# A change to a kernel

A Trainium2 kernel in raw Bass. Each change is traced through the code before it is run; then its result is given, and at the end why.

## The inputs

From the reference program:

~~~python
kernel_name = 'mk_pixart_seq_d1_seqx_r4_4d4d7d'
~~~

The reference program's inputs, by name, type and shape:

~~~text
x: float32 [4, 1024, 256]
cond_1024: float32 [4, 256]
ctx_768: float32 [4, 77, 192]
L0_xcond_ln1_w: float32 [256]
L0_xcond_ln1_b: float32 [256]
L0_xcond_g1_w: float32 [256, 256]
L0_xcond_g1_b: float32 [256]
L0_xcond_b1_w: float32 [256, 256]
L0_xcond_b1_b: float32 [256]
L0_xcond_ln2_w: float32 [256]
L0_xcond_ln2_b: float32 [256]
L0_xcond_g2_w: float32 [256, 256]
L0_xcond_g2_b: float32 [256]
L0_xcond_b2_w: float32 [256, 256]
L0_xcond_b2_b: float32 [256]
L0_xcond_sa_wq: float32 [256, 1024]
L0_xcond_sa_wkv: float32 [256, 2048]
L0_xcond_sa_wo: float32 [1024, 256]
L0_xcond_sa_bo: float32 [256]
L0_xcond_ca_lnc_w: float32 [192]
L0_xcond_ca_lnc_b: float32 [192]
L0_xcond_ca_wq: float32 [256, 1024]
L0_xcond_ca_wkv: float32 [192, 2048]
L0_xcond_ca_wo: float32 [1024, 256]
L0_xcond_ca_bo: float32 [256]
L0_xcond_ff_w1: float32 [256, 1024]
L0_xcond_ff_b1: float32 [1024]
L0_xcond_ff_w2: float32 [1024, 256]
L0_xcond_ff_b2: float32 [256]
~~~

## The kernel

This version passes the check below. Parts that the changes do not touch are left out, as marked.

~~~python
from contextlib import ExitStack
import numpy as np
import concourse.bass as bass
from concourse import mybir
F32 = mybir.dt.float32
F16 = mybir.dt.float16
ALU = mybir.AluOpType
ACT = mybir.ActivationFunctionType
AX_X = mybir.AxisListType.X
P = 128
B, N, D = 4, 1024, 256
M, DC = 77, 192
H, DH = 16, 64
MID = H * DH
HID = 4 * D
PAIRS = H // 2
TT = N // P
KD = D // P
KM = MID // P
HALF = N // 2
DH2 = 2 * DH
EPS = 1e-5
WS = 64.0
MS = 64.0
def clear_semaphores(nc, sems):
    nc.all_engine_barrier()
    nc.clear_and_free_semaphores(sems)
    nc.all_engine_barrier()
def prepare(nc, tag, consts, x_src, cond, norm, weights, xT_hi, xT_lo, context=None):
    lnw, lnb, gw, gb, bw, bb = norm
    with ExitStack() as ctx:
        def sb(name, shape, dt=F32):
            return ctx.enter_context(nc.sbuf_tensor(f"{tag}_{name}", shape, dt))
        sems = []
        ctx.callback(clear_semaphores, nc, sems)
# ... lines 36 to 72 stand in the diff
        s_wlo = sem("s_wlo")
# ... lines 74 to 84 stand in the diff
            crow = sb("crow", [M, 2, DC])
            s_c = sem("s_c")
            s_cn = sem("s_cn")
# ... lines 88 to 275 stand in the diff
    return (j >> 3) & (B - 1), bass.ds((j & (PAIRS - 1)) * P, P)
def split_product(pe, out, k_tiles, lhs, rhs, lhs_at, rhs_at, start=True, stop=True):
    terms = [(k, a, b) for k in k_tiles for a, b in ((0, 0), (1, 0), (0, 1))]
    for i, (k, a, b) in enumerate(terms):
        ins = pe.matmul(out, lhs[a][lhs_at(k)], rhs[b][rhs_at(k)], start=(start and i == 0),
                        stop=(stop and i == len(terms) - 1))
    return ins
def output_projection(pe, o_hi, o_lo, wo, ps_y, s_y, s_yr, b, s_ot, parts):
    o, last = (o_hi, o_lo), KM - 1
    def product(t, ks, start, stop):
        ts = slice(t * P, (t + 1) * P)
        return split_product(pe, ps_y[t % 4], ks, o, wo, lambda k: (slice(None), k, ts),
                             lambda k: (slice(None), k, slice(None)), start, stop)
    pe.wait_ge(s_ot, 1 + parts * (KM * b + last))
    for t in range(4):
        product(t, range(last), True, False)
    for t in range(4):
        if t == 0:
            pe.wait_ge(s_ot, 1 + parts * (KM * b + last) + 1)
        product(t, (last,), False, True).then_inc(s_y, 1)
# ... lines 296 to 299 left out
def self_attention(nc, consts, x_src, x_dst, bo, xT, wq, wk, wv, wo):
# ... lines 301 to 305 left out
    with ExitStack() as ctx:
        def sb(name, shape, dt=F32):
            return ctx.enter_context(nc.sbuf_tensor(f"sa_{name}", shape, dt))
        def ps(name, shape):
            return ctx.enter_context(nc.psum_tensor(f"sa_{name}", shape, F32))
        def sem(name):
            return ctx.enter_context(nc.semaphore(f"sa_{name}"))
# ... lines 313 to 327 left out
        xr = sb("xr", [P, TT, D])
        bo_row = sb("bo_row", [P, 1, D])
# ... lines 330 to 334 left out
        ps_turn = [ps(f"ps_turn{i}", [P, HALF]) for i in range(2)]
        ps_y = [ps_s[i // 2][:, i % 2 * HALF:i % 2 * HALF + D] for i in range(4)]
        s_init = sem("s_init")
        s_bo = sem("s_bo")
        s_x = sem("s_x")
        s_xb = sem("s_xb")
# ... lines 341 to 345 left out
        s_hi = sem("s_hi")
        s_lo = sem("s_lo")
# ... lines 348 to 372 left out
        block = ctx.enter_context(nc.Block())
        x_v = x_src.rearrange("b (t p) d -> b p t d", p=P)
        y_v = x_dst.rearrange("b (t p) d -> b p t d", p=P)
        @block.sync
        def _(sp):
# ... lines 378 to 382 left out
            def stack(j, par):
                for i in range(2):
                    sp.wait_ge(s_hi, 2 * j + i + 1)
# ... lines 386 to 390 left out
                    sp.wait_ge(s_lo, 2 * j + i + 1)
                    for x in range(2):
                        dst = (k_hl[DH:P], q_lm[0:DH])[i]
                        sp.dma_start(dst[:, par, x, :], lo[DH * x:DH * x + DH, i, :]).then_inc(s_stack[i], 16)
            sp.dma_start(bo_row[:, 0, :], bo.partition_broadcast(P)).then_inc(s_bo, 16)
# ... lines 396 to 399 left out
            for b in range(B):
                if b >= 1:
                    sp.wait_ge(s_out, 16 * b)
                sp.dma_start(xr[:], x_v[b]).then_inc(s_x, 16)
# ... lines 404 to 415 left out
        @block.gpsimd
        def _(pool):
            def rotate(j, i, table):
                pool.wait_ge(s_swap[i], 32 * j + 32)
                if table == 0:
                    pool.tensor_tensor(raw[:, i, :], raw[:, i, :], ropeC[:, :], ALU.mult).then_inc(s_cos, 1)
                else:
                    pool.tensor_tensor(swp[:, i, :], swp[:, i, :], ropeS[:, :], ALU.mult).then_inc(s_sin, 1)
            def low(j, i):
                pool.wait_ge(s_hi, 2 * j + i + 1)
                pool.wait_ge(s_stack[i], 96 * j)
                pool.tensor_tensor(lo[:, i, :], raw[:, i, :], hi[:, i, :], ALU.subtract).then_inc(s_lo, 1)
            def add_probs(g, kt):
# ... lines 429 to 434 left out
                pool.tensor_tensor(acc[:, 0, :], before, probs[:, kt % 2, 0, :], ALU.add).then_inc(s_acc0, 1)
# ... lines 436 to 448 left out
        def _(pe):
            def project(j, first):
                b, cols = pair_at(j)
# ... lines 452 to 461 left out
            def project_v(j):
                b, cols = pair_at(j)
# ... lines 464 to 487 left out
            def scores(par, x, kt, c):
                cs, ks = slice(c * HALF, (c + 1) * HALF), slice(kt * P, (kt + 1) * P)
                pe.matmul(ps_s[x][:, cs], k_hl[:, par, x, ks], q_hh[:, par, x, cs], start=True, stop=False)
                return pe.matmul(ps_s[x][:, cs], k_h1[:, par, x, ks], q_lm[:, par, x, cs], start=False, stop=True)
            def values(par, kt, c):
                cs = slice(c * HALF, (c + 1) * HALF)
# ... lines 494 to 565 left out
        def _(act):
# ... lines 567 to 713 left out
def project_context(nc, consts, cT, wk, wv, k_hh, k_lo, v_all):
    ropeC, ropeS = consts["ropeC"], consts["ropeS"]
    PH = PAIRS // 2
    with ExitStack() as ctx:
        def sb(name, shape, dt=F32):
            return ctx.enter_context(nc.sbuf_tensor(f"cv_{name}", shape, dt))
        sems = []
        ctx.callback(clear_semaphores, nc, sems)
        def sem(name):
            sems.append(nc.alloc_semaphore(f"cv_{name}"))
            return sems[-1]
# ... lines 725 to 738 left out
        s_hi = sem("s_hi")
        s_lo = sem("s_lo")
        s_stack = sem("s_stack")
        block = ctx.enter_context(nc.Block())
# ... lines 743 to 745 left out
        def _(sp):
            for n in range(2):
                sp.wait_ge(s_k_r, PH * (n + 1))
                sp.dma_start(swp[0:P:2, half(n)], raw[1:P:2, half(n)]).then_inc(s_swap[n], 16)
                sp.dma_start(swp[1:P:2, half(n)], raw[0:P:2, half(n)]).then_inc(s_swap[n], 16)
            for n in range(2):
                sp.wait_ge(s_hi, n + 1)
                for x in range(2):
                    for dst in (k_hh[0:DH], k_hh[DH:P]):
                        sp.dma_start(dst[:, half(n), x], hi[DH * x:DH * x + DH, half(n)]).then_inc(s_stack, 16)
                sp.wait_ge(s_lo, n + 1)
                for x in range(2):
                    sp.dma_start(k_lo[:, half(n), x], lo[DH * x:DH * x + DH, half(n)]).then_inc(s_stack, 16)
            sp.wait_ge(s_stack, 16 * 12)
        @block.tensor
        def _(pe):
            for pair in range(PAIRS):
                split_product(pe, banks[pair][:, 0:B * M].rearrange("p (b m) -> p b m", m=M), range(KD), wk, cT,
                              lambda k: (slice(None), k, slice(pair * P, (pair + 1) * P)),
                              lambda k: (slice(None), slice(None), k, slice(0, M))).then_inc(s_k_w, 1)
            for n in range(2 * B):
                b, cs = n // 2, slice(n % 2 * HALF, (n % 2 + 1) * HALF)
                pe.wait_ge(s_k_r, n + 1)
                split_product(pe, banks[n][0:M, :], range(KD), cT, wv, lambda k: (slice(None), b, k, slice(0, M)),
                              lambda k: (slice(None), k, cs)).then_inc(s_v_w, 1)
        @block.scalar
        def _(act):
            for pair in range(PAIRS):
                act.wait_ge(s_k_w, pair + 1)
                act.activation(raw[:, pair], banks[pair][:, 0:B * M].rearrange("p (b m) -> p b m", m=M), ACT.Copy,
                               scale=1.0 / WS).then_inc(s_k_r, 1)
            for n in range(2 * B):
                act.wait_ge(s_v_w, n + 1)
                act.activation(v_all[:, n // 2, n % 2 * HALF:(n % 2 + 1) * HALF], banks[n][0:M, :], ACT.Copy,
                               scale=1.0 / WS).then_inc(s_v_r, 1)
                if n in (1, 5):
                    i = n // 4
                    act.wait_ge(s_rot, i + 1)
                    act.activation(hi[:, half(i)], rot[:, half(i)], ACT.Copy).then_inc(s_hi, 1)
        @block.vector
        def _(dve):
            def rows(buffer, n):
                return buffer[:, half(n)].rearrange("p a b m -> p (a b) m")
            def table(rope):
                return rope[:, 0:M].rearrange("p (a m) -> p a m", a=1).broadcast_to([P, PH * B, M])
            for n in range(2):
                dve.wait_ge(s_k_r, PH * (n + 1))
                dve.tensor_tensor(rows(rot, n), rows(raw, n), table(ropeC), ALU.mult).then_inc(s_cos, 1)
            for n in range(2):
                dve.wait_ge(s_swap[n], 32)
                dve.tensor_tensor(rows(swp, n), rows(swp, n), table(ropeS), ALU.mult).then_inc(s_sin, 1)
                dve.wait_ge(s_cos, n + 1)
                dve.wait_ge(s_sin, n + 1)
                dve.tensor_tensor(rows(rot, n), rows(rot, n), rows(swp, n), ALU.add).then_inc(s_rot, 1)
            for n in range(2):
                dve.wait_ge(s_hi, n + 1)
                dve.tensor_tensor(rows(lo, n), rows(rot, n), rows(hi, n), ALU.subtract).then_inc(s_lo, 1)
def cross_attention(nc, consts, x_src, x_dst, bo, xT, k_hh, k_lo, v_all, wq, wo):
    ropeC, ropeS = consts["ropeC"], consts["ropeS"]
    with ExitStack() as ctx:
        def sb(name, shape, dt=F32):
            return ctx.enter_context(nc.sbuf_tensor(f"ca_{name}", shape, dt))
        def ps(name, shape):
            return ctx.enter_context(nc.psum_tensor(f"ca_{name}", shape, F32))
        def sem(name):
            return ctx.enter_context(nc.semaphore(f"ca_{name}"))
# ... lines 812 to 818 left out
        ident = sb("ident", [P, P])
# ... lines 820 to 835 left out
        s_x = sem("s_x")
        s_xb = sem("s_xb")
# ... lines 838 to 842 left out
        s_hi = sem("s_hi")
        s_lo = sem("s_lo")
# ... lines 845 to 863 left out
        block = ctx.enter_context(nc.Block())
        x_v = x_src.rearrange("b (t p) d -> b p t d", p=P)
        y_v = x_dst.rearrange("b (t p) d -> b p t d", p=P)
        @block.sync
        def _(sp):
# ... lines 869 to 902 left out
        def _(pool):
            def rotate(j, par, used=None):
                if used is not None:
                    pool.wait_ge(s_lo, used)
                pool.wait_ge(s_q_r, 2 * j + 2)
                pool.tensor_tensor(rot[:, par, :], raw[:, par, :], ropeC[:, :], ALU.mult).then_inc(s_cos, 1)
                pool.wait_ge(s_swap[par], 32 * (j >> 1) + 32)
                pool.tensor_tensor(swp[:, par, :], swp[:, par, :], ropeS[:, :], ALU.mult).then_inc(s_sin, 1)
            def normalise(j, par):
                pool.wait_ge(s_inv, 2 * j + 2)
                pool.tensor_tensor(e[:, par, 1], e[:, par, 1],
                                   inv[:, par, 1, :].rearrange("p (t a) -> p t a", a=1).broadcast_to([P, TT, M]),
                                   ALU.mult).then_inc(s_prob1, 1)
            def pick_values(j, par):
                b, cols = pair_at(j)
                pool.tensor_copy(v_pair[:, par, :], v_all[:, b, cols]).then_inc(s_v, 1)
            rotate(0, 0)
            rotate(1, 1)
            rotate(2, 0, 1)
            pick_values(0, 0)
            with pool.Fori(0, B * PAIRS // 2) as gg:
                for par in range(2):
                    g = gg * 2 + par
                    normalise(g, par)
                    pool.wait_ge(s_pv, 1 + g)
                    pick_values(g + 1, 1 - par)
                    rotate(g + 3, 1 - par, g + 2)
        @block.tensor
        def _(pe):
            def project(j, c):
                b, cols = pair_at(j)
                split_product(pe, ps_turn[c][:, :], range(KD), wq, xT, lambda k: (slice(None), k, cols),
                              lambda k: (slice(None), b, k, slice(c * HALF, (c + 1) * HALF))).then_inc(s_q_w, 1)
# ... lines 936 to 943 left out
            def transposes(par, x):
                for t in range(TT):
                    ins = pe.transpose(ps_pt[0:M, t * P:(t + 1) * P], e[:, par, x, t, :], ident[:, :])
# ... lines 947 to 958 left out
            def values(g, par):
# ... lines 960 to 962 left out
                for c in range(2):
                    for x in range(2):
                        cs = slice(c * HALF, (c + 1) * HALF)
                        ins = pe.matmul(ps_o[DH * x:DH * x + DH, cs], v_pair[:, par, DH * x:DH * x + DH],
                                        pT[:, x, cs], start=True, stop=True)
# ... lines 968 to 996 left out
        @block.scalar
        def _(act):
            def evacuate(j, par, c):
                act.wait_ge(s_q_w, 2 * j + c + 1)
                act.activation(raw[:, par, c * HALF:(c + 1) * HALF], ps_turn[c][:, :], ACT.Copy,
                               scale=1.0 / WS).then_inc(s_q_r, 1)
            def high(j, par):
                act.wait_ge(s_rot, j + 1)
                act.activation(hi[:], rot[:, par, :], ACT.Copy).then_inc(s_hi, 1)
            def exponentials(j, par, x):
                act.wait_ge(s_sc_r, 2 * j + x + 1)
                act.activation(e[:, par, x], e[:, par, x], ACT.Exp, scale=float(DH) ** -0.5).then_inc(s_e, 1)
            def untranspose(g, x):
                act.wait_ge(s_pt_w, 2 * g + x + 1)
                act.activation(pT[:, x, :], ps_pt[0:M, :], ACT.Copy).then_inc(s_pt_r, 1)
# ... lines 1012 to 1016 left out
            act.wait_ge(s_lo, 1)
# ... lines 1018 to 1023 left out
            def split_output(g, p):
                act.wait_ge(s_pv, 1 + g + 1)
                act.activation(o_hi[:, p, :], ps_o[:], ACT.Copy).then_inc(s_ohi, 1)
            def iteration(g, p, par, first=False):
# ... lines 1028 to 1033 left out
                act.wait_ge(s_lo, g + 2)
# ... lines 1035 to 1046 left out
        @block.vector
        def _(dve):
            def rotated(j, par):
                dve.wait_ge(s_sin, j + 1)
                dve.wait_ge(s_cos, j + 1)
                dve.tensor_tensor(rot[:, par, :], rot[:, par, :], swp[:, par, :], ALU.add).then_inc(s_rot, 1)
            def low(j, par):
                dve.wait_ge(s_hi, j + 1)
                dve.tensor_tensor(lo[:], rot[:, par, :], hi[:], ALU.subtract).then_inc(s_lo, 1)
            def shift(j, par, x):
                dve.wait_ge(s_sc_w, 2 * j + x + 1)
                dve.reduce_max(mx[:, x, :], ps_sc[:, :, 0:M], AX_X).then_inc(s_mx, 1)
                dve.wait_ge(s_mx, 2 * j + x + 1)
                dve.tensor_tensor(e[:, par, x], ps_sc[:, :, 0:M],
                                  mx[:, x, :].rearrange("p (t a) -> p t a", a=1).broadcast_to([P, TT, M]),
                                  ALU.subtract).then_inc(s_sc_r, 1)
            def totals(j, par, x):
# ... lines 1064 to 1066 left out
                dve.reciprocal(inv[:, par, x, :], total[:, x, :]).then_inc(s_inv, 1)
                if x == 0:
                    dve.wait_ge(s_inv, 2 * j + 1)
                    dve.tensor_tensor(e[:, par, 0], e[:, par, 0],
                                      inv[:, par, 0, :].rearrange("p (t a) -> p t a", a=1).broadcast_to([P, TT, M]),
                                      ALU.mult).then_inc(s_prob0, 1)
            dve.sem_inc(s_ot, 1)
            dve.sem_inc(s_yr, 1)
            for j in range(2):
                rotated(j, j)
                if j == 1:
                    dve.wait_ge(s_stack[0], 64)
                low(j, j)
            shift(0, 0, 0)
            shift(0, 0, 1)
            totals(0, 0, 0)
            dve.wait_ge(s_bo, 16)
            def split_output(g, p):
                dve.wait_ge(s_ohi, g + 1)
                dve.tensor_tensor(o_lo[:, p, :], ps_o[:], o_hi[:, p, :], ALU.subtract).then_inc(s_ot, 1)
            def iteration(g, p, par, first=False):
                shift(g + 1, 1 - par, 0)
                rotated(g + 2, par)
                totals(g, par, 1)
                if not first:
# ... lines 1092 to 1099 stand in the diff
                iteration(b * PAIRS, 0, 0, first=True)
                with dve.Fori(0, PAIRS // 2 - 1) as pp:
                    iteration(b * PAIRS + pp * 2 + 1, pp * 2 + 1, 1)
                    iteration(b * PAIRS + pp * 2 + 2, pp * 2 + 2, 0)
                iteration(b * PAIRS + PAIRS - 1, PAIRS - 1, 1)
                split_output(b * PAIRS + PAIRS - 1, PAIRS - 1)
                dve.wait_ge(s_xb, b + 1)
                for t in range(TT):
                    dve.wait_ge(s_y, TT * b + t + 1)
                    dve.scalar_tensor_tensor(out=xr[:, t, :], in0=ps_y[t % 4], scalar=1.0 / WS, in1=xr[:, t, :],
                                             op0=ALU.mult, op1=ALU.add).then_inc(s_yr, 1)
def feed_forward(nc, tag, x_src, x_dst, b1, b2, xT, w1, w2):
    with ExitStack() as ctx:
        def sb(name, shape, dt=F32):
            return ctx.enter_context(nc.sbuf_tensor(f"{tag}_{name}", shape, dt))
        def sem(name):
            return ctx.enter_context(nc.semaphore(f"{tag}_{name}"))
        hid = sb("hid", [P, 2, N])
        h_hi = sb("h_hi", [P, KM, N], F16)
        h_lo = sb("h_lo", [P, KM, N], F16)
        xr = sb("xr", [P, 2, TT, D])
        b1_col = sb("b1_col", [P, KM])
        b2_row = sb("b2_row", [P, 1, D])
        ps_h = [ctx.enter_context(nc.psum_tensor(f"{tag}_ps_h{i}", [P, N], F32)) for i in range(2)]
        ps_y = [ctx.enter_context(nc.psum_tensor(f"{tag}_ps_y{i}", [P, HALF], F32)) for i in range(4)]
        s_b = sem("s_b")
        s_x = [sem("s_x0"), sem("s_x1")]
        s_xb = sem("s_xb")
        s_h = sem("s_h")
        s_g = sem("s_g")
        s_hi = sem("s_hi")
        s_lo = sem("s_lo")
# ... lines 1132 to 1134 left out
        block = ctx.enter_context(nc.Block())
        x_v = x_src.rearrange("b (t p) d -> b p t d", p=P)
        y_v = x_dst.rearrange("b (t p) d -> b p t d", p=P)
        @block.sync
        def _(sp):
            sp.dma_start(b1_col[:], b1.rearrange("(k p) -> p k", p=P),
                         allow_slow_non_contiguous=True).then_inc(s_b, 16)
            sp.dma_start(b2_row[:, 0, :], b2.partition_broadcast(P)).then_inc(s_b, 16)
            sp.dma_start(xr[:, 0], x_v[0]).then_inc(s_x[0], 16)
            for b in range(B):
                if b + 1 < B:
                    if b >= 1:
                        sp.wait_ge(s_out, 16 * b)
                    sp.dma_start(xr[:, 1 - b % 2], x_v[b + 1]).then_inc(s_x[1 - b % 2], 16)
                sp.wait_ge(s_yr, 1 + TT * b + TT)
                sp.dma_start(y_v[b], xr[:, b % 2]).then_inc(s_out, 16)
            sp.wait_ge(s_out, 16 * B)
        @block.tensor
        def _(pe):
            with pe.Fori(0, B) as b:
                for m in range(KM):
                    n = KM * b + m
                    if m >= 2:
                        pe.wait_ge(s_g, 1 + n - 1)
                    else:
                        pe.wait_ge(s_g, 1 + KM * b)
                    for c in range(2):
                        cs, ms = slice(c * HALF, (c + 1) * HALF), slice(m * P, (m + 1) * P)
                        ins = split_product(pe, ps_h[m % 2][:, cs], range(KD), w1, xT, lambda k, ms=ms: (slice(None), k, ms),
                                            lambda k, cs=cs: (slice(None), b, k, cs))
                    ins.then_inc(s_h, 1)
                pe.wait_ge(s_yr, 1 + TT * b)
                output_projection(pe, h_hi, h_lo, w2, [t[:, 0:D] for t in ps_y], s_y, s_yr, b, s_lo, 1)
        @block.scalar
        def _(act):
            act.sem_inc(s_g, 1)
            act.wait_ge(s_b, 32)
            with act.Fori(0, B) as b:
                for m in range(KM):
                    act.wait_ge(s_h, KM * b + m + 1)
                    if m >= 2:
                        act.wait_ge(s_lo, 1 + KM * b + m - 1)
                    act.activation(hid[:, m % 2, :], ps_h[m % 2][:, :], ACT.Gelu, bias=b1_col[:, m:m + 1],
                                   scale=1.0 / WS).then_inc(s_g, 1)
        @block.vector
        def _(dve):
            dve.sem_inc(s_yr, 1)
            dve.sem_inc(s_lo, 1)
            dve.wait_ge(s_b, 32)
            with dve.Fori(0, B // 2) as bb:
                for par in range(2):
                    b = bb * 2 + par
                    dve.wait_ge(s_x[par], 16 * bb + 16)
                    dve.tensor_tensor(xr[:, par], xr[:, par], b2_row[:].broadcast_to([P, TT, D]),
                                      ALU.add).then_inc(s_xb, 1)
                    for m in range(KM):
                        n = KM * b + m + 1
                        dve.wait_ge(s_g, 1 + n)
                        dve.tensor_copy(h_hi[:, m, :], hid[:, m % 2, :]).then_inc(s_hi, 1)
                        dve.wait_ge(s_hi, n)
                        dve.tensor_tensor(h_lo[:, m, :], hid[:, m % 2, :], h_hi[:, m, :],
                                          ALU.subtract).then_inc(s_lo, 1)
                    dve.wait_ge(s_xb, b + 1)
                    for t in range(TT):
                        dve.wait_ge(s_y, TT * b + t + 1)
                        dve.scalar_tensor_tensor(out=xr[:, par, t, :], in0=ps_y[t % 4][:, 0:D], scalar=1.0 / WS,
                                                 in1=xr[:, par, t, :], op0=ALU.mult, op1=ALU.add).then_inc(s_yr, 1)
def load_constants(nc, consts, cosines, sines):
    with ExitStack() as ctx:
        ident = ctx.enter_context(nc.sbuf_tensor("const_ident", [P, P], F32))
        s_load = ctx.enter_context(nc.semaphore("const_load"))
        s_made = ctx.enter_context(nc.semaphore("const_made"))
        block = ctx.enter_context(nc.Block())
        @block.sync
        def _(sp):
            sp.dma_start(ident[:], consts["identity"]).then_inc(s_load, 16)
            sp.dma_start(consts["ropeC"][:], cosines).then_inc(s_load, 16)
            sp.dma_start(consts["ropeS"][:], sines).then_inc(s_load, 16)
            sp.wait_ge(s_load, 48)
        @block.vector
        def _(dve):
            dve.memset(consts["ones32"][:], 1.0).then_inc(s_made, 1)
            dve.wait_ge(s_load, 48)
            dve.tensor_copy(consts["ident16"][:], ident[:]).then_inc(s_made, 1)
def program(nc, a, identity, cosines, sines, out):
    with ExitStack() as top:
        def keep(name, shape, dt=F32):
            return top.enter_context(nc.sbuf_tensor(name, shape, dt))
        consts = {"identity": identity, "ident16": keep("ident16", [P, P], F16),
                  "ropeC": keep("ropeC", [P, N]), "ropeS": keep("ropeS", [P, N]), "ones32": keep("ones32", [P, DH])}
        x1 = nc.dram_tensor("x_after_self", (B, N, D), F32, kind="Internal").ap()
        x2 = nc.dram_tensor("x_after_cross", (B, N, D), F32, kind="Internal").ap()
        xT = (keep("xT_hi", [P, B, KD, N], F16), keep("xT_lo", [P, B, KD, N], F16))
        load_constants(nc, consts, cosines, sines)
        def units(src, pair, width):
            hi, lo = pair
            rows = src.shape[0]
            if width == N:
                return [(src[k * P:min(rows, (k + 1) * P), :], hi[:, k, :], lo[:, k, :]) for k in range(-(-rows // P))]
            n = N // width
            return [(src[k * P:(k + n) * P, :].rearrange("(k p) n -> p k n", p=P),
                     hi[:, k:k + n, :].rearrange("p k n -> p (k n)"), lo[:, k:k + n, :].rearrange("p k n -> p (k n)"))
                    for k in range(0, rows // P, n)]
        def split_pair(ctx, name, k, width):
            return tuple(ctx.enter_context(nc.sbuf_tensor(f"{name}_{part}", [P, k, width], F16)) for part in ("hi", "lo"))
        norm1 = [a[n] for n in ("ln1_w", "ln1_b", "g1_w", "g1_b", "b1_w", "b1_b")]
        norm2 = [a[n] for n in ("ln2_w", "ln2_b", "g2_w", "g2_b", "b2_w", "b2_b")]
        for tag, src in (("sa", a["x"]), ("ca", x1)):
            with ExitStack() as ctx:
                wq, wo = split_pair(ctx, f"{tag}_wq", KD, MID), split_pair(ctx, f"{tag}_wo", KM, D)
# ... lines 1245 to 1251 left out
                else:
                    cT = tuple(ctx.enter_context(nc.sbuf_tensor(f"cT_{part}", [P, B, KD, M], F16))
                               for part in ("hi", "lo"))
                    prepare(nc, "cap", consts, src, a["cond_1024"], norm1, pieces, *xT,
                            context=(a["ctx_768"], a["ca_lnc_w"], a["ca_lnc_b"], *cT))
# ... lines 1257 to 1267 left out
def rope_tables():
    inv = (np.float32(1.0) / np.float32(10000.0) ** (np.arange(0, DH, 2, dtype=np.float32) / np.float32(DH)))
    ang = inv.astype(np.float32)[:, None] * np.arange(N, dtype=np.float32)[None, :]
    rows = np.arange(P) % DH // 2
# ... lines 1272 to 1287 left out
~~~

## The check

Each version is built for the chip and then run in the instruction-level simulator with its race detector on. The run must end, and the outputs must be finite and agree with the reference within bounds. A version can fail by a data race, a semaphore race, a deadlock, NaN or inf, wrong values, a read of memory that it has not written, or a refusal by the build. The simulator fills memory that was never written with NaN and refuses most reads of bytes that still belong to an earlier tile. The race detector takes semaphore waits and drains, with what follows from them, as order. Queue order serves between TensorE's matmuls and transposes, except in the row-tile case below; on another engine it does not order a compute instruction's write after an earlier compute instruction's read, whatever the distance. It also counts as data races, when nothing orders them, two engines on one PSUM bank and 32-partition quadrant, reads included; two matmuls from different row tiles of one tiling mode into one bank and quadrant; and two Pool instructions in which different Q7 cores both read or both write the same 16 partitions, the cores being counted from each operand's start partition. A wait on an engine's compute instruction covers its earlier compute instructions. Most reads of SBUF or PSUM bytes last written under another tensor's name are refused, padding included.

## Change 1, to the kernel above

~~~diff
--- before.py
+++ after.py
@@ -36,37 +36,30 @@
         def sem(name):
             sems.append(nc.alloc_semaphore(f"{tag}_{name}"))
             return sems[-1]
-        short = [n for n, w in enumerate(weights) if w[0].shape[0] < P]
-        units = weights
-        staged = sb("staged", [P, len(units), N])
+        staged = sb("staged", [P, len(weights), N])
         xs = sb("xs", [P, B, TT, D])
-        xh = sb("xh", [P, 2, TT, D])
-        rows = sb("rows", [P, 4, D])
+        xn = sb("xn", [P, 4, HALF])
+        cols = sb("cols", [P, 4, KD])
         condT = sb("condT", [P, KD, B])
-        cond_wide = sb("cond_wide", [P, KD, B, P])
         gates = sb("gates", [P, 2, KD, D])
-        ones = sb("ones", [P, P])
         ident = sb("ident", [P, P])
-        gam = sb("gam", [P, B, D])
-        bet = sb("bet", [P, B, D])
-        tmp = sb("tmp", [P, B, 2, D])
-        tiles = B * TT
-        cols = tiles + (B if context is not None else 0)
-        stats = sb("stats", [P, cols, 6])
-        mv = sb("mv", [P, cols, 2])
-        var = sb("var", [P, cols])
-        root = sb("root", [P, cols])
-        rstd = sb("rstd", [P, cols])
-        newton = sb("newton", [P, cols])
-        ps_gate = [ctx.enter_context(nc.psum_tensor(f"{tag}_gate{i}", [P, 2, D], F32)) for i in range(4)]
+        tmp = sb("tmp", [P, 2, KD, B])
+        gam = sb("gam", [P, KD, B])
+        bet = sb("bet", [P, KD, B])
+        groups = B + (context is not None)
+        stats = sb("stats", [P, groups, TT, 6])
+        mv = sb("mv", [P, groups, TT, 2])
+        var = sb("var", [P, groups, TT])
+        root = sb("root", [P, groups, TT])
+        rstd = sb("rstd", [P, groups, TT])
+        newton = sb("newton", [P, groups, TT])
+        shift = sb("shift", [P, B, TT])
+        ps_gate = ctx.enter_context(nc.psum_tensor(f"{tag}_gate", [P, 2, KD, B], F32))
         ps_t = [ctx.enter_context(nc.psum_tensor(f"{tag}_t{i}", [P, HALF], F32)) for i in range(4)]
         s_ident = sem("s_ident")
         s_par = sem("s_par")
         s_w = sem("s_w")
         s_x = [sem(f"s_x{b}") for b in range(B)]
-        s_ones = sem("s_ones")
-        s_zero = sem("s_zero")
-        s_wide = sem("s_wide")
         s_gate = sem("s_gate")
         s_tab = sem("s_tab")
         s_whi = sem("s_whi")
@@ -74,11 +67,13 @@
         s_stat = sem("s_stat")
         s_root = sem("s_root")
         s_xc = sem("s_xc")
+        s_tr = sem("s_tr")
         s_xn = sem("s_xn")
-        s_xb = sem("s_xb")
-        s_tr = sem("s_tr")
         s_hi = sem("s_hi")
         s_lo = sem("s_lo")
+        VARIANCE, STEPS = 3, 8
+        order = [0, 1, 2, B, 3] if context is not None else [0, 1, 2, 3]
+        first_w = [0, 0] + [len(weights) * n // (B - 1) for n in range(1, B)]
         if context is not None:
             c_src, c_w, c_b, cT_hi, cT_lo = context
             cs = sb("cs", [M, B, DC])
@@ -88,188 +83,197 @@
             s_ct = sem("s_ct")
             s_chi = sem("s_chi")
             s_clo = sem("s_clo")
-            c_parts = [(k, (P, DC - P)[k], ps_gate[k].rearrange("p a d -> p (a d)")[0:(P, DC - P)[k], 0:B * M])
-                       for k in range(2)]
+            ps_c = [ctx.enter_context(nc.psum_tensor(f"{tag}_c{k}", [P, HALF], F32)) for k in range(2)]
+            c_parts = [(k, rows, ps_c[k][0:rows, 0:B * M]) for k, rows in enumerate((P, DC - P))]
         block = ctx.enter_context(nc.Block())
         @block.sync
         def _(sp):
             x_v = x_src.rearrange("b (t p) d -> b p t d", p=P)
+            sp.dma_start(xs[:, 0], x_v[0]).then_inc(s_x[0], 16)
             sp.dma_start(ident[:], consts["identity"]).then_inc(s_ident, 16)
-            sp.dma_start(xs[:, 0], x_v[0]).then_inc(s_x[0], 16)
             for k in range(KD):
                 sp.dma_start(condT[:, k, :], cond[:, k * P:(k + 1) * P].rearrange("b p -> p b"),
                              allow_slow_non_contiguous=True).then_inc(s_par, 16)
             for i, w in enumerate((gw, bw)):
                 sp.dma_start(gates[:, i], w.rearrange("(k p) n -> p k n", p=P)).then_inc(s_par, 16)
             for i, v in enumerate((lnw, lnb, gb, bb)):
-                sp.dma_start(rows[:, i, :], v.partition_broadcast(P)).then_inc(s_par, 16)
+                sp.dma_start(cols[:, i, :], v.rearrange("(k p) -> p k", p=P),
+                             allow_slow_non_contiguous=True).then_inc(s_par, 16)
             for b in range(1, B):
                 sp.dma_start(xs[:, b], x_v[b]).then_inc(s_x[b], 16)
             if context is not None:
                 sp.dma_start(cs[:], c_src.rearrange("b m d -> m b d")).then_inc(s_c, 16)
                 sp.dma_start(crow[:, 0, :], c_w.partition_broadcast(M)).then_inc(s_c, 16)
                 sp.dma_start(crow[:, 1, :], c_b.partition_broadcast(M)).then_inc(s_c, 16)
-            if short:
-                sp.wait_ge(s_zero, 1)
-            for n, (src, _, _) in enumerate(units):
+            for n, (src, _, _) in enumerate(weights):
                 dst = staged[0:src.shape[0], n, :]
                 if len(src.shape) == 3:
                     dst = dst.rearrange("p (a b) -> p a b", b=src.shape[2])
                 sp.dma_start(dst, src).then_inc(s_w, 16)
         @block.gpsimd
         def _(pool):
-            if context is not None:
-                pool.memset(mv[:, tiles:cols, :], 1.0)
-            pool.memset(ones[:], 1.0).then_inc(s_ones, 1)
-            for n in short:
-                ins = pool.memset(staged[:, n, :], 0.0)
-            if short:
-                ins.then_inc(s_zero, 1)
-            pool.wait_ge(s_tab, 5 * B)
-            for b in range(B):
-                pool.wait_ge(s_xn, b + 1)
-                pool.tensor_tensor(xh[:, b % 2], xh[:, b % 2], bet[:, b:b + 1, :].broadcast_to([P, TT, D]),
-                                   ALU.add).then_inc(s_xb, 1)
-        @block.scalar
-        def _(act):
-            act.wait_ge(s_stat, 3)
-            act.activation(root[:], var[:], ACT.Sqrt).then_inc(s_root, 1)
-            act.wait_ge(s_w, 16 * len(units))
-            for n in range(len(units)):
-                if context is not None and n == len(units) // 2:
-                    for k, rows_k, src in c_parts:
-                        act.wait_ge(s_ct, k + 1)
-                        act.activation(cT_hi[0:rows_k, :, k, :], src.rearrange("p (b m) -> p b m", m=M),
-                                       ACT.Copy).then_inc(s_chi, 1)
-                act.activation(units[n][1], staged[:, n, :], ACT.Copy, scale=WS).then_inc(s_whi, 1)
             for b in range(B):
                 for n in range(4):
                     k, h = n // 2, n % 2
-                    act.wait_ge(s_tr, 4 * b + n + 1)
-                    act.activation(xT_hi[:, b, k, h * HALF:(h + 1) * HALF], ps_t[n][:, :],
-                                   ACT.Copy).then_inc(s_hi, 1)
+                    pool.wait_ge(s_hi, 4 * b + n + 1)
+                    pool.tensor_tensor(xT_lo[:, b, k, h * HALF:(h + 1) * HALF], xn[:, n, :],
+                                       xT_hi[:, b, k, h * HALF:(h + 1) * HALF], ALU.subtract).then_inc(s_lo, 1)
+        @block.scalar
+        def _(act):
+            def deviations(i):
+                rows, tiles = (P, TT) if order[i] < B else (M, B)
+                at = (slice(0, rows), order[i], slice(0, tiles))
+                act.wait_ge(s_stat, STEPS * i + VARIANCE)
+                act.activation(root[at], var[at], ACT.Sqrt).then_inc(s_root, 1)
+            def normalise(b):
+                act.wait_ge(s_stat, STEPS * (order.index(b) + 1))
+                for t in range(TT):
+                    ins = act.activation(xs[:, b, t, :], xs[:, b, t, :], ACT.Identity, bias=shift[:, b, t:t + 1],
+                                         scale=rstd[:, b, t:t + 1])
+                ins.then_inc(s_xc, 1)
+            deviations(0)
+            normalise(0)
+            for b in range(B):
+                if b + 1 < B:
+                    deviations(order.index(b + 1))
+                    normalise(b + 1)
+                if context is not None and b == 1:
+                    deviations(order.index(B))
+                if context is not None and b == 2:
+                    for k, rows, src in c_parts:
+                        act.wait_ge(s_ct, k + 1)
+                        act.activation(cT_hi[0:rows, :, k, :], src.rearrange("p (b m) -> p b m", m=M),
+                                       ACT.Copy).then_inc(s_chi, 1)
+                for n in range(4):
+                    k, h = n // 2, n % 2
+                    act.wait_ge(s_xn, 4 * b + n + 1)
+                    act.activation(xT_hi[:, b, k, h * HALF:(h + 1) * HALF], xn[:, n, :], ACT.Copy).then_inc(s_hi, 1)
+                if b == 1:
+                    act.wait_ge(s_w, 16 * len(weights))
+                for src, w_hi, _, n in ((*w, n) for n, w in enumerate(weights) if first_w[b] <= n < first_w[b + 1]):
+                    rows = min(P, src.shape[0])
+                    act.activation(w_hi[0:rows], staged[0:rows, n, :], ACT.Copy, scale=WS).then_inc(s_whi, 1)
         @block.tensor
         def _(pe):
+            pe.wait_ge(s_par, 16 * 8)
+            for i in range(2):
+                for m in range(KD):
+                    for k in range(KD):
+                        ins = pe.matmul(ps_gate[:, i, m, :], gates[:, i, k, m * P:(m + 1) * P], condT[:, k, :],
+                                        start=(k == 0), stop=(k == KD - 1))
+            ins.then_inc(s_gate, 1)
             pe.wait_ge(s_ident, 16)
-            if context is not None:
-                pe.wait_ge(s_cn, 3)
-                for k, rows_k, dst in c_parts:
-                    for b in range(B):
-                        ins = pe.transpose(dst[:, b * M:(b + 1) * M], cs[:, b, k * P:k * P + rows_k], ident[0:M, 0:M])
-                    ins.then_inc(s_ct, 1)
-                pe.wait_ge(s_clo, 2)
-            pe.wait_ge(s_par, 16 * 8)
-            pe.wait_ge(s_wide, 1)
             for b in range(B):
-                for i in range(2):
-                    for k in range(KD):
-                        ins = pe.matmul(ps_gate[b][:, i, :], cond_wide[:, k, b, :], gates[:, i, k, :],
-                                        start=(k == 0), stop=(k == KD - 1))
-                ins.then_inc(s_gate, 1)
-            for b in range(B):
-                pe.wait_ge(s_xb, b + 1)
+                pe.wait_ge(s_xc, b + 1)
                 for n in range(4):
                     k, h = n // 2, n % 2
                     if b >= 1:
-                        pe.wait_ge(s_lo, 4 * (b - 1) + n + 1)
+                        pe.wait_ge(s_xn, 4 * (b - 1) + n + 1)
                     for q in range(4):
-                        ins = pe.transpose(ps_t[n][:, q * P:(q + 1) * P], xh[:, b % 2, 4 * h + q, k * P:(k + 1) * P],
+                        ins = pe.transpose(ps_t[n][:, q * P:(q + 1) * P], xs[:, b, 4 * h + q, k * P:(k + 1) * P],
                                            ident[:, :])
                     ins.then_inc(s_tr, 1)
+                if context is not None and b == 2:
+                    pe.wait_ge(s_cn, 3)
+                    for k, rows, dst in c_parts:
+                        for c in range(B):
+                            ins = pe.transpose(dst[:, c * M:(c + 1) * M], cs[:, c, k * P:k * P + rows], ident[0:M, 0:M])
+                        ins.then_inc(s_ct, 1)
         @block.vector
         def _(dve):
+            def variances(i, source, tiles, rows):
+                group = order[i]
+                for t in range(tiles):
+                    ins = dve.bn_stats(stats[0:rows, group, t, :], source[:, t, :])
+                ins.then_inc(s_stat, 1)
+                dve.wait_ge(s_stat, STEPS * i + 1)
+                for t in range(tiles):
+                    ins = dve.bn_aggr(mv[0:rows, group, t, :], stats[0:rows, group, t, :])
+                ins.then_inc(s_stat, 1)
+                dve.wait_ge(s_stat, STEPS * i + 2)
+                dve.tensor_scalar(var[0:rows, group, 0:tiles], mv[0:rows, group, 0:tiles, 1], EPS, None,
+                                  ALU.add).then_inc(s_stat, 1)
+            def reciprocals(i, tiles, rows):
+                group = order[i]
+                at = (slice(0, rows), group, slice(0, tiles))
+                dve.wait_ge(s_root, i + 1)
+                dve.reciprocal(rstd[at], root[at]).then_inc(s_stat, 1)
+                dve.wait_ge(s_stat, STEPS * i + 4)
+                dve.tensor_tensor(newton[at], rstd[at], rstd[at], ALU.mult).then_inc(s_stat, 1)
+                dve.wait_ge(s_stat, STEPS * i + 5)
+                dve.scalar_tensor_tensor(out=newton[at], in0=newton[at], scalar=-0.5, in1=var[at], op0=ALU.mult,
+                                         op1=ALU.mult).then_inc(s_stat, 1)
+                dve.wait_ge(s_stat, STEPS * i + 6)
+                ins = dve.scalar_tensor_tensor(out=rstd[at], in0=newton[at], scalar=1.5, in1=rstd[at], op0=ALU.add,
+                                               op1=ALU.mult)
+                if group == B:
+                    ins.then_inc(s_stat, 2)
+                    return
+                ins.then_inc(s_stat, 1)
+                dve.wait_ge(s_stat, STEPS * i + 7)
+                dve.scalar_tensor_tensor(out=shift[:, group, :], in0=mv[:, group, :, 0], scalar=-1.0, in1=rstd[at],
+                                         op0=ALU.mult, op1=ALU.mult).then_inc(s_stat, 1)
+            def tables():
+                def wide(i, n):
+                    return cols[:, i:i + n, :].rearrange("p i (k a) -> p (i k) a", a=1).broadcast_to([P, n * KD, B])
+                dve.wait_ge(s_gate, 1)
+                dve.tensor_tensor(tmp.rearrange("p i k b -> p (i k) b"), ps_gate.rearrange("p i k b -> p (i k) b"),
+                                  wide(2, 2), ALU.add).then_inc(s_tab, 1)
+                dve.wait_ge(s_tab, 1)
+                for i, dst in enumerate((gam, bet)):
+                    dve.scalar_tensor_tensor(out=dst[:], in0=tmp[:, 0], scalar=1.0, in1=wide(i, 1), op0=ALU.add,
+                                             op1=ALU.mult).then_inc(s_tab, 1)
+                dve.wait_ge(s_tab, 3)
+                dve.tensor_tensor(bet[:], bet[:], tmp[:, 1], ALU.add).then_inc(s_tab, 1)
+                dve.wait_ge(s_tab, 4)
+            def context_norm():
+                dve.wait_ge(s_c, 48)
+                variances(order.index(B), cs, B, M)
+                reciprocals(order.index(B), B, M)
+                dve.wait_ge(s_stat, STEPS * (order.index(B) + 1))
+                for b in range(B):
+                    ins = dve.tensor_scalar(cs[:, b, :], cs[:, b, :], mv[0:M, B, b, 0:1], rstd[0:M, B, b:b + 1],
+                                            ALU.subtract, ALU.mult)
+                ins.then_inc(s_cn, 1)
+                for i, op in enumerate((ALU.mult, ALU.add)):
+                    dve.wait_ge(s_cn, i + 1)
+                    dve.tensor_tensor(cs[:], cs[:], crow[:, i:i + 1, :].broadcast_to([M, B, DC]), op).then_inc(s_cn, 1)
             if context is not None:
                 dve.memset(cT_hi[DC - P:P, :, 1, :], 0.0)
                 dve.memset(cT_lo[DC - P:P, :, 1, :], 0.0)
-            dve.wait_ge(s_par, 16 * 8)
-            dve.wait_ge(s_ones, 1)
-            for k in range(KD):
-                for b in range(B):
-                    ins = dve.tensor_scalar(cond_wide[:, k, b, :], ones[:, :], condT[:, k, b:b + 1], None, ALU.mult)
-            ins.then_inc(s_wide, 1)
+            for n, (src, w_hi, w_lo) in enumerate(weights):
+                if src.shape[0] < P:
+                    dve.memset(w_hi[src.shape[0]:P], 0.0)
+                    dve.memset(w_lo[src.shape[0]:P], 0.0)
+            dve.wait_ge(s_x[0], 16)
+            variances(0, xs[:, 0], TT, P)
+            reciprocals(0, TT, P)
             for b in range(B):
-                dve.wait_ge(s_x[b], 16)
-                for t in range(TT):
-                    ins = dve.bn_stats(stats[:, b * TT + t, :], xs[:, b, t, :])
-            if context is not None:
-                dve.wait_ge(s_c, 48)
-                for b in range(B):
-                    ins = dve.bn_stats(stats[0:M, tiles + b, :], cs[:, b, :])
-            ins.then_inc(s_stat, 1)
-            dve.wait_ge(s_stat, 1)
-            for n in range(cols):
-                rows_n = P if n < tiles else M
-                ins = dve.bn_aggr(mv[0:rows_n, n, :], stats[0:rows_n, n, :])
-            ins.then_inc(s_stat, 1)
-            dve.wait_ge(s_stat, 2)
-            dve.tensor_scalar(var[:], mv[:, :, 1], EPS, None, ALU.add).then_inc(s_stat, 1)
-            dve.wait_ge(s_root, 1)
-            dve.reciprocal(rstd[:], root[:]).then_inc(s_stat, 1)
-            dve.wait_ge(s_stat, 4)
-            dve.tensor_tensor(newton[:], rstd[:], rstd[:], ALU.mult).then_inc(s_stat, 1)
-            dve.wait_ge(s_stat, 5)
-            dve.scalar_tensor_tensor(out=newton[:], in0=newton[:], scalar=-0.5, in1=var[:], op0=ALU.mult,
-                                     op1=ALU.mult).then_inc(s_stat, 1)
-            dve.wait_ge(s_stat, 6)
-            dve.scalar_tensor_tensor(out=rstd[:], in0=newton[:], scalar=1.5, in1=rstd[:], op0=ALU.add,
-                                     op1=ALU.mult).then_inc(s_stat, 1)
-            dve.wait_ge(s_stat, 7)
-            if context is not None:
-                for b in range(B):
-                    n = tiles + b
-                    ins = dve.tensor_scalar(cs[:, b, :], cs[:, b, :], mv[0:M, n, 0:1], rstd[0:M, n:n + 1],
-                                            ALU.subtract, ALU.mult)
-                ins.then_inc(s_cn, 1)
-                dve.wait_ge(s_cn, 1)
-                dve.tensor_tensor(cs[:], cs[:], crow[:, 0:1, :].broadcast_to([M, B, DC]), ALU.mult).then_inc(s_cn, 1)
-                dve.wait_ge(s_cn, 2)
-                dve.tensor_tensor(cs[:], cs[:], crow[:, 1:2, :].broadcast_to([M, B, DC]), ALU.add).then_inc(s_cn, 1)
-            def tokens(b):
-                if b >= 2:
-                    dve.wait_ge(s_tr, 4 * (b - 1))
-                for t in range(TT):
-                    n = b * TT + t
-                    ins = dve.tensor_scalar(xh[:, b % 2, t, :], xs[:, b, t, :], mv[:, n, 0:1], rstd[:, n:n + 1],
-                                            ALU.subtract, ALU.mult)
-                ins.then_inc(s_xc, 1)
-                dve.wait_ge(s_xc, b + 1)
+                if b + 1 < B:
+                    dve.wait_ge(s_x[b + 1], 16)
+                    variances(order.index(b + 1), xs[:, b + 1], TT, P)
+                    reciprocals(order.index(b + 1), TT, P)
                 if b == 0:
-                    dve.wait_ge(s_tab, 5 * B)
-                dve.tensor_tensor(xh[:, b % 2], xh[:, b % 2], gam[:, b:b + 1, :].broadcast_to([P, TT, D]),
-                                  ALU.mult).then_inc(s_xn, 1)
-            def tokens_lo(b):
+                    tables()
+                if context is not None and b == 1:
+                    context_norm()
                 for n in range(4):
-                    k, h = n // 2, n % 2
-                    dve.wait_ge(s_hi, 4 * b + n + 1)
-                    dve.tensor_tensor(xT_lo[:, b, k, h * HALF:(h + 1) * HALF], ps_t[n][:, :],
-                                      xT_hi[:, b, k, h * HALF:(h + 1) * HALF], ALU.subtract).then_inc(s_lo, 1)
-            if context is not None:
-                for k, rows_k, src in c_parts:
-                    dve.wait_ge(s_chi, k + 1)
-                    dve.tensor_tensor(cT_lo[0:rows_k, :, k, :], src.rearrange("p (b m) -> p b m", m=M),
-                                      cT_hi[0:rows_k, :, k, :], ALU.subtract).then_inc(s_clo, 1)
-            for b in range(B):
-                dve.wait_ge(s_gate, b + 1)
-                for i in range(2):
-                    dve.tensor_tensor(tmp[:, b, i, :], ps_gate[b][:, i, :], rows[:, 2 + i, :], ALU.add).then_inc(s_tab, 1)
-            for b in range(B):
-                dve.wait_ge(s_tab, 2 * b + 2)
-                for i, dst in enumerate((gam, bet)):
-                    dve.scalar_tensor_tensor(out=dst[:, b, :], in0=tmp[:, b, 0, :], scalar=1.0, in1=rows[:, i, :],
-                                             op0=ALU.add, op1=ALU.mult).then_inc(s_tab, 1)
-            for b in range(B):
-                dve.wait_ge(s_tab, 2 * B + 2 * b + 2)
-                dve.tensor_tensor(bet[:, b, :], bet[:, b, :], tmp[:, b, 1, :], ALU.add).then_inc(s_tab, 1)
-            for b in range(B):
-                tokens(b)
-                for n in range(b * len(units) // B, (b + 1) * len(units) // B):
+                    dve.wait_ge(s_tr, 4 * b + n + 1)
+                    if b >= 1:
+                        dve.wait_ge(s_lo, 4 * (b - 1) + n + 1)
+                    dve.tensor_scalar(xn[:, n, :], ps_t[n][:, :], gam[:, n // 2, b:b + 1], bet[:, n // 2, b:b + 1],
+                                      ALU.mult, ALU.add).then_inc(s_xn, 1)
+                if context is not None and b == 2:
+                    for k, rows, src in c_parts:
+                        dve.wait_ge(s_chi, k + 1)
+                        dve.tensor_tensor(cT_lo[0:rows, :, k, :], src.rearrange("p (b m) -> p b m", m=M),
+                                          cT_hi[0:rows, :, k, :], ALU.subtract).then_inc(s_clo, 1)
+                for n in range(first_w[b], first_w[b + 1]):
+                    src, w_hi, w_lo = weights[n]
+                    rows = min(P, src.shape[0])
                     dve.wait_ge(s_whi, n + 1)
-                    _, w_hi, w_lo = units[n]
-                    dve.scalar_tensor_tensor(out=w_lo, in0=staged[:, n, :], scalar=WS, in1=w_hi, op0=ALU.mult,
-                                             op1=ALU.subtract).then_inc(s_wlo, 1)
-                if b >= 1:
-                    tokens_lo(b - 1)
-            tokens_lo(B - 1)
+                    dve.scalar_tensor_tensor(out=w_lo[0:rows], in0=staged[0:rows, n, :], scalar=WS,
+                                             in1=w_hi[0:rows], op0=ALU.mult, op1=ALU.subtract).then_inc(s_wlo, 1)
 def pair_at(j):
     if isinstance(j, int):
         return j // PAIRS % B, bass.ds(j % PAIRS * P, P)
@@ -1092,8 +1096,8 @@
                     split_output(g - 1, p - 1)
                 dve.wait_ge(s_stack[1 - par], 64 * (((g + 1) >> 1) + 1))
                 low(g + 2, par)
+                shift(g + 1, 1 - par, 1)
                 totals(g + 1, 1 - par, 0)
-                shift(g + 1, 1 - par, 1)
             with dve.Fori(0, B) as b:
                 dve.wait_ge(s_x, 16 * b + 16)
                 dve.tensor_tensor(xr[:], xr[:], bo_row[:].broadcast_to([P, TT, D]), ALU.add).then_inc(s_xb, 1)
~~~

### Trace

1. Hunks in order.
 - Buffers: `xh`, `rows`, `cond_wide`, `ones` and the wide `gam`/`bet` go. `xn [P,4,HALF]`, `cols [P,4,KD]`, `shift` and per-group `stats/mv/var/root/rstd/newton` arrive. `ps_gate` becomes one tensor of 16 fp32 per partition; `ps_t` stays at four banks.
 - Semaphores: `s_ones`, `s_zero`, `s_wide`, `s_xb` go. `VARIANCE, STEPS = 3, 8`, `order` and `first_w` arrive.
 - Context: `ps_c`, two PSUM tensors of HALF columns.
 - sync: `xs[:,0]` loads first, `cols` loads as columns, the zero wait goes.
 - gpsimd: now computes `xT_lo = xn - xT_hi`.
 - scalar: Sqrt per group, normalisation in place on `xs`, `xT_hi` from `xn`, weight highs.
 - tensor: gate matmuls with batch in the free dimension, transposes of `xs`, context transposes at b = 2.
 - vector: per-group statistics, tables, context norm, `xn`, weight lows.
 - cross_attention: `totals(g + 1, 1 - par, 0)` and `shift(g + 1, 1 - par, 1)` swap places.

2. PSUM space. `ps_gate` is 2*2*4*4 = 64 bytes, and each `ps_t` and `ps_c` is 2 KiB. With context the sum is 64 + 4*2048 + 2*2048 = 12,352 bytes, within 16 KiB. If the gate is packed at 64 bytes without bank rounding, `ps_t` starts at byte 64 and each 512-column tensor would straddle two banks. A transpose writes only 128 columns, yet one slice would then cross a bank end. The base allocation `ps_y[t % 4]`, banks and halves were all whole banks, so no printed line tells whether the allocator pads. Can the question be closed? The Trainium skill's PSUM page limits a matmul output to one bank; the allocator's rounding is not printed. It is unknown builder behaviour and the verdict cannot rest on it.

3. SBUF. `xh` (16 KiB), `rows` (4), `cond_wide` (4), `gam`/`bet` (8) and `tmp` (8) disappear, while `xn` adds 8 KiB. `staged` keeps its size. The footprint falls.

4. Statistics counts. For group index i, `variances` gives 3 increments: totals 8i+1, 8i+2, 8i+3. `reciprocals` gives +4, +5, +6, +7, and `shift` gives +8; the context group gives 2 at the last step, also 8. `act.wait_ge(s_stat, STEPS*i + VARIANCE)` needs 8i+3, and the Sqrt increments `s_root` to i+1. The order of DVE: batch 0 (i=0), batch 1 (i=1), at b=1 batch 2 (i=2), then `context_norm` with i=3, at b=2 batch 3 with i=4. `order = [0,1,2,B,3]` agrees. Scalar: `deviations(0)`, then b=0 batch 1, b=1 batch 2 and the context, b=2 batch 3. It agrees too. All `s_stat` increments are on DVE, each followed by a wait or in queue order. Could 8i+1 be met by an unfinished earlier instruction? Except after the context group, whose 32 is waited for, `variances(i+1)` follows an increment to 8(i+1) not waited for, but the engine queue is strict FIFO and only DVE increments, so values are reached in order.

5. Are reads after writes on DVE covered? `bn_aggr` waits 8i+1, `var` 8i+2. `reciprocals` waits on `s_root`, which follows Sqrt, which waited 8i+3. `newton` in `scalar_tensor_tensor` reads `var`, complete. The last step reads `newton` after 8i+6, and `shift` reads `rstd` after 8i+7. `mv[:, group, :, 0]` is old. In `context_norm` the wait `STEPS*(3+1)` = 32 is reached by the increment of 2. The context `rstd` write overwrites what `newton[at]` read; that is waited.
 - WAR: `rstd[at]` written by step 7 after `newton` read it at step 5; the wait of 8i+6 covers it.

6. Normalise on scalar: `func(scale*in + bias)` with `bias=shift[:, b, t]` = -mean*rstd and scale `rstd`: (x - mean)*rstd, correct. `s_stat >= 8*(index+1)` covers DVE's `bn_stats` reads of `xs`, so the in-place write is ordered; the data load is transitively covered through DVE's `s_x` wait. Each tile t is read and written by one instruction. The `[P,1]` scale operand is legal on ScalarE.

7. Transposes and `xn`. PE waits `s_xc >= b+1`, then writes `ps_t[n]`; for b>=1 it waits `s_xn >= 4(b-1)+n+1`, the DVE read of that bank. DVE waits `s_tr >= 4b+n+1`, and for b>=1 `s_lo >= 4(b-1)+n+1`, the Pool read of `xn[:, n]`. The scalar read of `xn[:, n]` came before `s_hi`, which Pool waited for, so it is covered. PE writes bank `ps_t[n]` while DVE reads `ps_t[n-1]`: different banks. Only DVE reads `ps_t`; Pool reads `xn` and `xT_hi`, both SBUF, so no PSUM operand reaches Pool. Pool's two reads in different queues start at partition 0, so each core keeps its own partitions.

8. Gate matmul: `lhsT = gates[:, i, k, m*P:...]` is [128 k, 128], moving `condT[:, k, :]` is [128, 4], out [128, 4] = gate column m. Groups in one bank run one after another: each start clears bits over the bank, but earlier groups are finished and data stays. Correct. fp32 operands and the `s_par` count: KD 2 + 2 + 4 = 8 DMAs, 128. `tables` waits `s_gate`, which DVE alone reads; PE then writes `ps_t`, other tensors. `ident` is waited at 16.

9. Tables. `tmp` = gate + `cols[2:4]`, i.e. gb and bb. `wide(2,2)` gives `[P, 4, B]`: (i k) merges because i step is KD. `gam = (tmp0+1)*lnw`, `bet = (tmp0+1)*lnb`, then + tmp1. `wide(i,1)` is [P, 2, B] against `dst[:]` [P, KD, B]. Counts 1, 3, 4 match. `cols` loads are covered through `s_gate`, since PE waited 128. The `xn` affine uses `gam[:, n//2, b:b+1]`, matching k and column partitions. Two pointer scalars are both fp32. The final wait of 4 covers DVE's own read.

10. Deadlock walk. DVE b=0: variances and reciprocals for batch 1 need `deviations(1)`; scalar reaches it after `normalise(0)`, which needs `s_stat` 8, earlier on DVE. Then `tables`, then `xn` b=0 needs `s_tr`, which needs `s_xc` 1. Scalar does `normalise(1)` at 16, then waits `s_xn`. At b=1 scalar waits `s_stat` 19, reached by DVE after its b=0 work, whose weight range `first_w[0:2]` is `[0,0]`, so empty. DVE needs `s_root` 3; scalar after b=0's hi. Scalar `normalise(2)` at 24, `deviations(3)` at 27 from `context_norm`. DVE then does `xn` b=1 and weights up to `len//3`, waiting `s_whi`. Scalar emits `s_whi` after `s_xn` 8. `first_w` for b=1: indices 1 and 2 give 0 and L/3. No cycle.

11. b=2. Scalar: `deviations(4)` needs 35, then `normalise(3)`, then waits `s_ct`. PE runs the context transposes after batch 2's transposes, which need `s_xn` 5..8, all done in DVE's b=1. `s_cn` 3 came in b=1. So `s_ct` arrives. Scalar then waits `s_xn` 9; DVE waits `s_tr` 9 and does not wait `s_chi` until after `xn`. `s_chi` comes before. For b=3, `first_w[3]..first_w[4]` is 2L/3..L; the list has 2 + 3 = 5 entries, indices 0 to 4. Good. PE b=3 needs `s_xc` 4. No cycle.
 - Scalar and DVE both read `ps_c`: DVE waits `s_chi` k+1. While DVE reads `ps_c[0]`, scalar may read `ps_c[1]`: different banks. PE writing `ps_c[1]` while scalar reads `ps_c[0]`: different banks.

12. Padding. Short sources zero `w_hi[rows:P]` and `w_lo[rows:P]` on DVE; scalar writes `w_hi[0:rows]` and DVE `w_lo[0:rows]`, disjoint. For 3-D sources `src.shape[0]` is P. A short weight has 64 rows, from DC = 192, so memsets start at 64, legal. `cT_hi[DC-P:P,:,1,:]` starts at 64 also. Nothing reads `staged` unwritten rows. The `var` Sqrt for the context uses `[0:M, B, 0:B]`, written, so no unwritten read.

13. Context `cs` normalise: `tensor_scalar` reads `mv` and `rstd` after 32; `cs` was read by `bn_stats`, complete. `s_cn` 1, 2, 3 match PE's wait of 3.

14. Cross-attention swap. New DVE order per iteration ends `shift(g+1, 1-par, 1)`, then `totals(g+1, 1-par, 0)`, where before `totals` came first. `totals(j, par, 0)` contains lines left out but ends with `s_inv` and `s_prob0`. Does scalar or PE need `s_prob0` before it produces `s_sc_w` 2(g+1)+2 that `shift(...,1)` awaits? `ps_sc` is a single tensor; PE's second scores wait on `s_sc_r`, given by `shift(g+1, ·, 0)` at the iteration's start. The prologue already runs `shift(0,0,0)`, `shift(0,0,1)`, `totals(0,0,0)` in this order. PE's loop body in lines 968 to 996 is left out. If PE transposes probabilities of g+1 before the second scores, a cycle would exist; but PE's transposes of g+1 belong to the next iteration, since the printed `values(g, par)` and `v_pair` serve g. No printed line shows such a dependence. Counts `s_mx`, `s_sc_r` and `s_inv` are per kind and monotone, so swapping does not change their order.

15. Dtypes and legality. `ACT.Identity` with pointer bias and scale is supported. Pool `tensor_tensor` from fp32 and fp16 into fp16 is ordinary. The transposes write fp32 from fp32. `xT_hi` from `xn` by Copy; `bn_stats` on `xs` with 256 columns is as before. The `cols` DMA is `[P, KD]` with single-element runs and the flag set, 16 DMA increments each.

16. Precision and range: normalising before transposing and applying gam after gives the same affine; `xT_lo` is the residual of the fp32 `xn`. Values match to rounding. `s_w` wait of 16*L is full; only DMA completion totals are awaited (`s_par` 128, `s_c` 48), so no partial count is used.

17. Weighing. The riskiest new access is the reuse of `xn[:, n]` by DVE against the scalar and Pool reads; `dve.wait_ge(s_lo, 4 * (b - 1) + n + 1)` closes it, with Pool's `s_hi` wait covering scalar. The remaining doubts are the PSUM placement after a 64-byte `ps_gate` and the left-out PE lines around the swap; neither printed code shows a failure. The forecast is a pass.

Verdict before the run: it passes the check (chance of passing: 71 in 100).

### Result

The version passed the check.

## Why change 1 passed

A near version read memory that it had not written, or went out of bounds:

~~~text
RuntimeError: Attempt to read data for sbuf tensor cap_var (id: 79) accessed memory that's potentially conflicting with
  - sa_acc (line 312, 
~~~

From that version to this one:

~~~diff
--- before.py
+++ after.py
@@ -122,7 +122,8 @@
         def _(act):
             def deviations(i):
-                group, rows = order[i], M if order[i] == B else P
+                rows, tiles = (P, TT) if order[i] < B else (M, B)
+                at = (slice(0, rows), order[i], slice(0, tiles))
                 act.wait_ge(s_stat, STEPS * i + VARIANCE)
-                act.activation(root[0:rows, group, :], var[0:rows, group, :], ACT.Sqrt).then_inc(s_root, 1)
+                act.activation(root[at], var[at], ACT.Sqrt).then_inc(s_root, 1)
             def normalise(b):
                 act.wait_ge(s_stat, STEPS * (order.index(b) + 1))
@@ -184,6 +185,5 @@
                 group = order[i]
                 for t in range(tiles):
-                    ins = dve.bn_stats(stats[0:rows, group, t, :], source[:, group % B, t, :] if group < B
-                                       else source[:, t, :])
+                    ins = dve.bn_stats(stats[0:rows, group, t, :], source[:, t, :])
                 ins.then_inc(s_stat, 1)
                 dve.wait_ge(s_stat, STEPS * i + 1)
@@ -247,10 +247,10 @@
                     dve.memset(w_lo[src.shape[0]:P], 0.0)
             dve.wait_ge(s_x[0], 16)
-            variances(0, xs, TT, P)
+            variances(0, xs[:, 0], TT, P)
             reciprocals(0, TT, P)
             for b in range(B):
                 if b + 1 < B:
                     dve.wait_ge(s_x[b + 1], 16)
-                    variances(order.index(b + 1), xs, TT, P)
+                    variances(order.index(b + 1), xs[:, b + 1], TT, P)
                     reciprocals(order.index(b + 1), TT, P)
                 if b == 0:
~~~

The easiest place to break is the context group. The buffers `var`, `root`, `rstd` and `newton` share one shape, as in `var = sb("var", [P, groups, TT])`, and TT is 8. The context has only B = 4 tiles on M = 77 partitions. `context_norm` calls `variances(order.index(B), cs, B, M)`, so DVE writes `var[0:M, 4, 0:4]` and leaves columns 4 to 7 of that group unwritten.

The scalar engine must stop at the same place. `rows, tiles = (P, TT) if order[i] < B else (M, B)` and `at = (slice(0, rows), order[i], slice(0, tiles))` limit the Sqrt to those four columns. DVE's `reciprocals` uses the same tuple form, and its `wait_ge(s_stat, STEPS * i + VARIANCE)` counterpart on the scalar side (27 for i = 3) orders the read after the write.

The near version ran `var[0:rows, group, :]`, all eight columns. Its message says a read of `cap_var` touched bytes that may conflict with `sa_acc`, a tensor of the earlier self-attention; of the bytes that Sqrt read for the context, only columns 4 to 7 had not been written under the name `cap_var`. The deciding rule is the check's: most reads of bytes last written under another tensor's name are refused, padding included. The other differing lines, the source indexing of `variances`, select the same tiles for every group.

On a chip. No chip run of this version is shown, and a pass in the simulator leaves that open.

The trace in hindsight. The forecast was right. Step 12 decided it: "`var` Sqrt for the context uses `[0:M, B, 0:B]`, written", the very place where the near version failed.

Step 2 is false in "were all whole banks": a `ps_y` entry in `self_attention` spans D = 256 fp32 columns, 1,024 bytes, half a bank. Step 3 is false where it lets `gam`, `bet` and `tmp` disappear: they stay, at 32, 32 and 64 bytes per partition, and the footprint still falls. Step 7 is false in "in different queues": Pool's two reads are the operands of one `tensor_tensor`.

The doubt in step 2 over the 64-byte `ps_gate` is settled for the build and the simulator: its placement was accepted. Step 14 rested on left-out PE lines and on a guess about which iteration the transposes belong to; the pass rules out the feared cycle in the simulator. The short-weight row count in step 12 depends in part on left-out lines that choose the pieces.

To carry over. When groups with different tile counts share one padded statistics buffer, check that each engine's read of a group stops at the rows and tiles actually written for it, since the check refuses most reads of bytes last written under another name.
